# A change to a kernel

A Trainium2 kernel in raw Bass. Each change is traced through the code before it is run; then its result is given, and at the end why.

## The inputs

The reference program's inputs, by name, type and shape:

~~~text
r_items: int32 [2048]
r_users: int32 [2048]
r_history_users: int32 [2048, 100]
L0_rec_item_table: float32 [12500, 128]
L0_rec_user_table: float32 [62500, 128]
L0_rec_W1: float32 [384, 1024]
L0_rec_b1: float32 [1024]
L0_rec_g1: float32 [1024]
L0_rec_be1: float32 [1024]
L0_rec_a1: float32 [1]
L0_rec_W2: float32 [1024, 512]
L0_rec_b2: float32 [512]
L0_rec_g2: float32 [512]
L0_rec_be2: float32 [512]
L0_rec_a2: float32 [1]
L0_rec_W3: float32 [512, 1]
L0_rec_b3: float32 [1]
~~~

## The kernel

This version passes the check below. Parts that the changes do not touch are left out, as marked.

~~~python
import itertools
from contextlib import ExitStack
import concourse.bass as bass
from concourse import mybir
P = 128
F32 = mybir.dt.float32
I32 = mybir.dt.int32
ALU = mybir.AluOpType
ACT = mybir.ActivationFunctionType
AX_X = mybir.AxisListType.X
GROUP = 4
GROUPS = 4
RING = GROUP * GROUPS
# ... lines 14 to 20 stand in the diff
CHUNK = 256
FILLERS = (10, 8)
SIGNED = 6
def recommender_kernel(nc, items, users, history, item_table, user_table, W1, b1, g1, be1, a1,
                       W2, b2, g2, be2, a2, W3, b3, out):
    B, HIST = history.shape
    N_ITEM, D = item_table.shape
    N_USER = user_table.shape[0]
    D_IN, D1 = W1.shape
    D2 = W2.shape[1]
    TILES = B // P
    KX, M1, M2 = D_IN // P, D1 // P, D2 // P
# ... lines 33 to 39 stand in the diff
    Z_POOL = 1
    EARLY = 8
    LOW, HIGH = HIST // 2, HIST - MIN_SLOTS
    BINS = HIGH - LOW + 1
    LAST, LAST_ITEM = N_USER - 1, N_ITEM - 1
# ... lines 45 to 51 stand in the diff
            return ctx.enter_context(nc.sbuf_tensor(name, shape, dt))
        def sem(name):
            return ctx.enter_context(nc.semaphore(name))
        h1 = sb("h1", [P, M1, B])
        w1 = sb("w1", [P, KX, D1])
        w2 = sb("w2", [P, M1, D2])
        wide = sb("wide", [P, 4 * B])
        work = sb("work", [P, 3 * M1 * CHUNK])
        WHOSE, OUT = HIST, HIST + 2
        ROW = HIST + 4
        people = wide[:, 0:TILES * ROW].rearrange("p (t x) -> p t x", x=ROW)
        at = TILES * ROW
        own_rows = [wide[:, at + i * TILES * D:at + (i + 1) * TILES * D].rearrange("p (s d) -> p s d", d=D) for i in range(2)]
        at += 2 * TILES * D
        slot_no = wide[:, at:at + COLS]
# ... lines 67 to 82 left out
        raw = work[:, COLS:COLS + GROUP * PAIRS]
        score = work[:, COLS + GROUP * PAIRS:COLS + 2 * GROUP * PAIRS]
# ... lines 85 to 130 left out
        rows = sb("rows", [P, RING, D])
        dev_sq = rows.rearrange("p j d -> p (j d)")
        assert RING * D >= M1 * CHUNK
        prod = sb("prod", [P, GROUP, D])
# ... lines 135 to 145 left out
        both_T = sb("both_T", [P, 3 * P])
        pooled_T = sb("pooled_T", [P, P])
        ident = sb("ident", [P, P])
        mean_of1 = sb("mean_of1", [P, P])
        ones = sb("ones", [P, P])
# ... lines 151 to 156 left out
        bias3 = sb("bias3", [P, 1])
        stats1 = sb("stats1", [P, M1, TILES, 6])
# ... lines 159 to 165 stand in the diff
        shift1 = sb("shift1", [P, M1])
        scale2 = sb("scale2", [P, M2])
        shift2 = sb("shift2", [P, M2])
# ... lines 169 to 174 stand in the diff
        var2 = sb("var2", [P, TILES])
        inv2 = sb("inv2", [P, TILES])
# ... lines 177 to 179 left out
        root_dry = sb("root_dry", [P, 1])
# ... lines 181 to 183 left out
        b1c, g1c, be1c = (par[:, i * M1:(i + 1) * M1] for i in range(3))
        b2c, g2c, be2c, w3c = (par[:, 3 * M1 + i * M2:3 * M1 + (i + 1) * M2] for i in range(4))
        ps = ctx.enter_context(nc.psum_tensor("ps", [P, 8, 512], F32))
# ... lines 187 to 199 left out
        hist_sign = [ps[:, 4 + 2 * i:6 + 2 * i, :].rearrange("p a f -> p (a f)")[:, 0:n_idx // 2] for i in range(2)]
        in_bin = ps[:, 4, 0:BINS * TILES].rearrange("p (c t) -> p c t", t=TILES)
        rows_ps = ps[:, 6, 0:ROW]
        own_ps = ps[:, 7, 0:2 * D]
        filler_ps = ps[:, 7, 3 * P:4 * P]
        par_ps = ps[:, 2, 256:256 + n_par]
        pooled_ps = ps[:, 1, 0:P]
        quarter_ps = ps[:, 1, :].rearrange("p (q d) -> p q d", d=D)
        l1_ps = ps[:, 2:4, :].rearrange("p a (m b) -> p (a m) b", b=P)
# ... lines 209 to 218 stand in the diff
        weighted_ps = [ps[:, i, :] for i in (5, 6, 7, 1, 2)]
        RING_W = 5
# ... lines 221 to 237 left out
        dried = sem("dried")
# ... lines 239 to 253 left out
        par_ready = sem("par_ready")
# ... lines 255 to 257 left out
        slot_no_made = sem("slot_no_made")
# ... lines 259 to 265 left out
        arrived = sem("arrived")
        stream_over = sem("stream_over")
# ... lines 268 to 274 left out
        dotted = sem("dotted")
        scored = sem("scored")
# ... lines 277 to 284 stand in the diff
        pooled_kept = sem("pooled_kept")
        l1_done = sem("l1_done")
        l1_kept = sem("l1_kept")
        stats_done = sem("stats_done")
        passed = sem("passed")
        aggregated = sem("aggregated")
        bn_rooted = [sem(f"bn_rooted{n}") for n in (1, 2)]
        bn_step = [sem(f"bn_step{n}") for n in (1, 2)]
        bn_ready = [sem(f"bn_ready{n}") for n in (1, 2)]
        normed_act = sem("normed_act")
        normed_other = sem("normed_other")
        normed_first = sem("normed_first")
        col_step = sem("col_step")
        col_summed = sem("col_summed")
        avg_ready = sem("avg_ready")
# ... lines 300 to 305 stand in the diff
        rooted = sem("rooted")
        arg_ready = sem("arg_ready")
# ... lines 308 to 338 left out
        def hold(eng, semaphore, value):
            if not isinstance(value, int) or value > 0:
                eng.wait_ge(semaphore, value)
        def hold_apart(eng, semaphore, value):
            hold(eng, semaphore, value)
            if not isinstance(value, int):
                eng.sem_inc(passed, 1)
# ... lines 346 to 349 left out
        def chunk(c):
            return slice(spans[c][0], spans[c][0] + spans[c][1])
        def tiles_of(c):
            return range(spans[c][0] // P, (spans[c][0] + spans[c][1]) // P)
        def dev_of(c):
            return dev[c % 3][:, 0:M1 * spans[c][1]]
        def by_block(flat, m):
            return flat.rearrange("p (m b) -> p m b", m=m)
# ... lines 358 to 364 stand in the diff
            return sum(len(by_other(x)) for x in range(1, c + 1))
        block = ctx.enter_context(nc.Block())
        @block.sync
        def _(sp):
            for i, of in enumerate((users, items)):
                sp.dma_start(ids_raw[:, i * TILES:(i + 1) * TILES], of.rearrange("(p t) -> p t", t=TILES)).then_inc(ids_loaded[i], 16)
            for i in range(2):
                half = slice(i * M1, (i + 1) * M1)
                sp.dma_start(hist_raw.rearrange("p (t h) -> p t h", h=HIST)[:, half, :],
                             history.rearrange("(p t) h -> p t h", t=TILES)[:, half, :]).then_inc(hist_loaded[i], 16)
            sp.dma_start(last_row[:, :], user_table[LAST:LAST + 1, :].to_broadcast([P, D])).then_inc(last_loaded, 16)
            sp.dma_start(last_item[:, :], item_table[LAST_ITEM:LAST_ITEM + 1, :].to_broadcast([P, D])).then_inc(last_loaded, 16)
            at = 0
            for v, m in ((b1, M1), (g1, M1), (be1, M1), (b2, M2), (g2, M2), (be2, M2)):
                sp.dma_start(par_rows[at:at + m, :], v.rearrange("(m p) -> m p", p=P)).then_inc(par_loaded, 16)
                at += m
            sp.dma_start(par_rows[at:at + M2, :], W3.rearrange("(m p) a -> m (p a)", p=P)).then_inc(par_loaded, 16)
            for i, a in enumerate((a1, a2)):
                sp.dma_start(alphas[:, i:i + 1], a.rearrange("(a b) -> a b", a=1).to_broadcast([P, 1])).then_inc(alphas_loaded, 16)
            sp.dma_start(bias3[:, :], b3.rearrange("(a b) -> a b", a=1).to_broadcast([P, 1])).then_inc(alphas_loaded, 16)
            sp.dma_start(w1[:, :, :], W1.rearrange("(k p) n -> p k n", p=P)).then_inc(w1_loaded, 16)
# ... lines 386 to 472 left out
            def normalise(c):
                for k in by_other(c):
                    nc.gpsimd.tensor_scalar(h1[:, k, chunk(c)], h1[:, k, chunk(c)], scale1[:, k:k + 1],
                                            shift1[:, k:k + 1], ALU.mult, ALU.add).then_inc(normed_other, 1)
# ... lines 477 to 528 left out
        def _(dve):
# ... lines 530 to 696 left out
            def layer1_stats(t):
                dve.wait_ge(l1_kept, M1 * (t + 1))
                for m in range(M1):
                    nc.vector.bn_stats(stats1[:, m, t, :], h1[:, m, t * P:(t + 1) * P]).then_inc(stats_done, 1)
            def weigh(g, t, op, bound, feed=False, round_no=None):
                hold(dve, arrived, g * GROUP + GROUP)
                at = bass.ds((g & (GROUPS - 1)) * GROUP, GROUP)
                pair = bass.ds(g * GROUP + t * GROUP, GROUP)
# ... lines 705 to 710 left out
                nc.vector.tensor_reduce(raw[:, pair], prod[:, :, :], AX_X, ALU.add).then_inc(dotted, 1)
                if round_no is not None:
                    hand_top(col, sorted_before[t] + round_no)
                hold(dve, dotted, g + (t + 1))
                nc.vector.scalar_tensor_tensor(score[:, pair], slot_no[:, bass.ds(g * GROUP, GROUP)], bound, raw[:, pair],
                                               op, ALU.mult).then_inc(scored, 1)
                if round_no is not None:
                    cut_top(t + 1, sorted_before[t] + round_no)
                if feed:
# ... lines 720 to 735 stand in the diff
                if t:
                    begin.append(dve.snap(begin[t] + next_slots))
                if t and not last:
                    next_slots = slots_of(t + 1)
                g0, g1 = begin[t] >> 2 if t else 0, begin[t + 1] >> 2
                assert GROUP == 4
                if t:
                    hold(dve, scored, g0 + t)
# ... lines 744 to 772 left out
                if last:
                    for i in range(GROUPS):
                        weigh(group(i), t, ALU.is_ge, from_begin, True)
                        if i in (1, 2):
                            dve.wait_ge(stats_done, M1 * (t - 1))
                            for m in range((i - 1) * 4, i * 4):
# ... lines 779 to 786 stand in the diff
                    rounds = rounds_of(next_slots)
                    sorted_before.append(sorted_before[t] + rounds)
# ... lines 789 to 821 left out
                if t < TILES - 1:
                    weigh(g1, t, ALU.is_lt, ends_f[:, t + 1:t + 2])
# ... lines 824 to 852 stand in the diff
            for k in by_other(0):
                nc.vector.tensor_scalar(h1[:, k, chunk(0)], h1[:, k, chunk(0)], scale1[:, k:k + 1],
                                        shift1[:, k:k + 1], ALU.mult, ALU.add).then_inc(normed_first, 1)
            def center(c):
                w = spans[c][1]
                dve.wait_ge(avg_ready, c + 1)
                if c >= 3:
                    dve.wait_ge(dice_done, 2 * (c - 2))
                nc.vector.tensor_tensor(by_block(dev_of(c), M1), h1[:, :, chunk(c)],
                                        avg_ps[c % 2][:, 0:w].unsqueeze(1).to_broadcast([P, M1, w]),
                                        ALU.subtract).then_inc(dev_ready, 1)
            def halve_squares(c, first):
# ... lines 865 to 878 stand in the diff
                if first:
                    dve.wait_ge(normed_act, sum(M1 - len(by_other(x)) for x in range(c + 1)))
                    dve.wait_ge(normed_other, others(c))
                    if c > DIRECT:
                        dve.wait_ge(col_summed, c - DIRECT)
                    nc.vector.tensor_tensor(half, h1[:, 0:4, chunk(c)], h1[:, 4:8, chunk(c)], ALU.add).then_inc(col_step, 1)
                else:
                    dve.wait_ge(col_step, 2 * (c - DIRECT) + 1)
                    nc.vector.tensor_tensor(half[:, 0:2, :], half[:, 0:2, :], half[:, 2:4, :], ALU.add).then_inc(col_step, 1)
                    dve.wait_ge(col_step, 2 * (c - DIRECT) + 2)
                    if c > DIRECT:
                        dve.wait_ge(avg_ready, c)
                    nc.vector.tensor_tensor(col_sum[:, 0:w], half[:, 0, :], half[:, 1, :], ALU.add).then_inc(col_summed, 1)
            def scale(c):
                w = spans[c][1]
                dve.wait_ge(rooted, c + 1)
                m = M1 if c else M1 // 2
                for k in range(0, M1, m):
                    of = by_block(dev_of(c), M1)[:, k:k + m, :]
                    nc.vector.tensor_tensor(of, of, inv_ps[c % 2][:, 0:w].unsqueeze(1).to_broadcast([P, m, w]),
                                            ALU.mult).then_inc(arg_ready, 1)
            def mix(c):
                if c == 0:
                    dve.wait_ge(par_ready, 6)
                for half in (slice(0, 4), slice(4, M1)):
                    dve.wait_ge(gated, c + 2 if c else half.stop // 4)
                    nc.vector.scalar_tensor_tensor(h1[:, half, chunk(c)], by_block(dev_of(c), M1)[:, half, :], over[:, 0:1],
                                                   h1[:, half, chunk(c)], ALU.add, ALU.mult).then_inc(dice_done, 1)
            def count_chunk(c):
                at, users_at = stats_of(c)
# ... lines 909 to 925 stand in the diff
            for c in range(3, N_SPANS):
                halve_squares(c, True)
                if c + 1 < N_SPANS:
                    halve_blocks(c + 1, True)
                halve_squares(c, False)
                if c + 1 < N_SPANS:
                    halve_blocks(c + 1, False)
                count_chunk(c - 2)
                scale(c)
# ... lines 935 to 938 left out
            at, users_at = stats_of(N_SPANS - 1)
            for k in range(M2):
                dve.wait_ge(l2_kept, M2 * (N_SPANS - 1) + k + 1)
                nc.vector.bn_stats(stats2[:, k, at, :], h2[:, k, users_at]).then_inc(l2_stats_done, 1)
                dve.wait_ge(l2_stats_done, M2 * (N_SPANS - 2) + k + 1)
                nc.vector.bn_aggr(mv[:, k, :], stats2[:, k, :, :].rearrange("p t s -> p (t s)")).then_inc(bn_step[1], 1)
            dve.wait_ge(bn_rooted[1], 1)
            nc.vector.tensor_tensor(scale2[:, :], bn_r[:, 0:M2], g2c, ALU.mult).then_inc(bn_step[1], 1)
            dve.wait_ge(bn_step[1], M2 + 1)
            nc.vector.tensor_tensor(bn_m[:, 0:M2], mv[:, 0:M2, 0], scale2[:, :], ALU.mult).then_inc(bn_step[1], 1)
# ... lines 949 to 997 left out
        def _(act):
# ... lines 999 to 1012 left out
            for i, half in enumerate(halves):
                act.wait_ge(hist_fixed, i + 1)
                nc.scalar.activation(hist_low[:, half], hist_fix[:, half], ACT.Relu, scale=-1.0,
                                     bias=half_no[:, 0:1]).then_inc(keys_low, 1)
            for i, half in enumerate(halves):
                act.wait_ge(keys_low, i + 1)
                nc.scalar.activation(people[:, i * M1:(i + 1) * M1, 0:HIST],
                                     hist_low[:, half].rearrange("p (t h) -> p t h", h=HIST), ACT.Relu, scale=-1.0,
                                     bias=last_no[:, 0:1]).then_inc(keys_fixed, 1)
# ... lines 1022 to 1030 left out
            for i in range(2):
                with act.Fori(0, more_of(act, i)) as s:
                    hold(act, own_landed[i], s * 16 + (OWN_SLOTS + 1) * 16)
                    nc.scalar.activation(own_rows[i][:, bass.ds(s + OWN_SLOTS, 1), :], next_row[:, i, :], ACT.Copy).then_inc(own_moved[i], 1)
            act.wait_ge(last_loaded, 32)
# ... lines 1036 to 1046 stand in the diff
                if not isinstance(g, int):
                    g = act.snap(g).with_bounds(max_val=HIST * (t + 1) // GROUP - 1)
                hold(act, scored, g + (t + 1))
                hold(act, pair_summed, g + (GROUPS if t == TILES - 1 else 1))
                at = (g & (GROUPS - 1)) * (GROUP * D)
                pair = g * GROUP + t * GROUP
                if not isinstance(g, int):
                    at, pair = act.snap(at), act.snap(pair)
                for j in range(GROUP):
                    to = end_rows[:, j, :] if t == TILES - 1 else scaled[:, bass.ds(at + j * D, D)]
                    sc = nc.scalar.activation(to, rows_flat[:, bass.ds(at + j * D, D)], ACT.Copy,
                                              scale=score[:, bass.ds(pair + j, 1)])
                sc.then_inc(rows_free, 1)
            def scale_end(g, t):
                last = t == TILES - 1
                g = act.snap(g).with_bounds(max_val=HIST * (t + 1) // GROUP - 1)
                if last:
                    hold(act, pair_summed, g + GROUPS)
# ... lines 1065 to 1075 stand in the diff
                begin.append(end_of(act, t))
                g0, g1 = begin[t] >> 2 if t else 0, begin[t + 1] >> 2
# ... lines 1078 to 1080 left out
                nc.scalar.activation(last_scaled[:, :], last_row[:, :], ACT.Copy,
                                     scale=last_weight[:, 0:1]).then_inc(last_ready, 1)
                for i in range(GROUPS):
                    scale_rows(g0 + i, t)
                    if i == 0:
                        act.wait_ge(turned, t + 1)
                        n = 3 * P if t else 2 * P
                        nc.scalar.activation(both_T[:, 0:n], turn_ps[:, 0:n], ACT.Copy).then_inc(both_kept, 1)
                    elif t and i < 3:
                        keep_layer1(t - 1, 4 * i - 4)
                    elif i == 1:
                        keep_rows(1)
                with act.Fori(g0 + GROUPS, g1) as g:
# ... lines 1094 to 1099 stand in the diff
                act.wait_ge(pooled, t + 1)
                if t < TILES - 1:
# ... lines 1102 to 1114 stand in the diff
                    if k not in by_other(c):
                        nc.scalar.activation(h1[:, k, chunk(c)], h1[:, k, chunk(c)], ACT.Identity,
# ... lines 1117 to 1141 stand in the diff
                    act.wait_ge(arg_ready, c + 2 if c else k + 1)
                    of = dev_of(c)[:, k * n:(k + 1) * n]
                    nc.scalar.activation(of, of, ACT.Sigmoid).then_inc(gated, 1)
            def keep_layer2(c):
                w = spans[c][1]
                for k in range(M2):
# ... lines 1148 to 1165 stand in the diff
                keep_layer2(c - 2)
                take_root(c)
                if c + 2 < N_SPANS:
                    normalise(c + 2)
                open_gate(c)
            keep_layer2(N_SPANS - 2)
            keep_layer2(N_SPANS - 1)
            act.wait_ge(bn_step[1], M2)
            nc.scalar.activation(bn_r[:, 0:M2], mv[:, 0:M2, 1], ACT.Abs_reciprocal_sqrt, bias=bn_eps[:, 0:1]).then_inc(bn_rooted[1], 1)
            act.wait_ge(bn_ready[1], 1)
            def normalise_z(k, of):
                nc.scalar.activation(h2[:, k, of], h2[:, k, of], ACT.Identity, bias=shift2[:, k:k + 1],
                                     scale=scale2[:, k:k + 1]).then_inc(z_normed, 1)
# ... lines 1179 to 1186 left out
            nc.scalar.activation(inv2[:, 0:EARLY], var2[:, 0:EARLY], ACT.Abs_reciprocal_sqrt).then_inc(rooted2, 1)
# ... lines 1188 to 1194 left out
        def _(pe):
# ... lines 1196 to 1258 left out
            pe.sem_inc(pair_summed, GROUPS)
            def keep_busy(count):
                for _ in range(count):
                    nc.tensor.matmul(idle_ps, ident[:, :], ident[:, :], start=True, stop=True)
            def layer1_own(t, blocks):
                if blocks.start == 0:
                    pe.wait_ge(both_kept, t + 1)
                if t:
# ... lines 1267 to 1284 stand in the diff
                    g = pe.snap(g).with_bounds(max_val=HIST * (t + 1) // GROUP - 1)
                at = (g & (GROUPS - 1)) * (GROUP * D)
                if not isinstance(g, int) and t < TILES - 1:
                    at = pe.snap(at)
                hold(pe, rows_free, g + 1)
                if t == TILES - 1:
                    for j in range(GROUP):
                        mm = nc.tensor.matmul(pooled_ps, end_rows[:, j, :], ident[:, :], start=(first and j == 0), stop=False,
                                              skip_group_check=True)
                else:
                    mm = nc.tensor.matmul(ps[:, 1, :], ident[:, :], scaled[:, bass.ds(at, GROUP * D)], start=first, stop=False,
                                          skip_group_check=True)
# ... lines 1297 to 1303 stand in the diff
                else:
                    pe.wait_ge(end_scaled, t + 1)
                    mm = nc.tensor.matmul(quarter_ps, ident[:, :], end_rows[:, :, :], start=False, stop=False,
                                          skip_group_check=True)
                mm.then_inc(pooled, 1)
            for t in range(TILES):
# ... lines 1310 to 1321 left out
                if t:
                    pe.wait_ge(both_kept, t)
                    for q in range(GROUP):
                        nc.tensor.matmul(turn_ps[:, 2 * P:3 * P], quarters[:, q, :], ident[:, :], start=(q == 0), stop=(q == GROUP - 1),
                                         skip_group_check=True)
# ... lines 1327 to 1338 left out
                elif t + 2 < TILES:
                    place_keys(t + 2, 0)
                add_rows(g0 + 2, t)
                layer1_own(t, range(0, 4))
                add_rows(g0 + 3, t)
# ... lines 1344 to 1349 stand in the diff
                    place_keys(t + 2, 1)
                if t == TILES - 1:
# ... lines 1352 to 1357 left out
            pe.wait_ge(slot_no_made, 4)
            pe.wait_ge(l1_kept, M1 * TILES)
            def product(c, o):
                w = spans[c][1]
                if o == 0 and c >= 2:
                    pe.wait_ge(l2_kept, M2 * (c - 1))
                for k in range(M1):
                    if o == 0 and k % 4 == 0:
                        pe.wait_ge(dice_done, 2 * c + k // 4 + 1)
                    mm = nc.tensor.matmul(l2_ps[c % 2][:, o, 0:w], w2[:, k, o * P:(o + 1) * P], h1[:, k, chunk(c)],
                                          start=(k == 0), stop=(k == M1 - 1))
                if o % 2:
                    mm.then_inc(l2_done, 1)
            def average(c, blocks):
                w = spans[c][1]
                if c >= 2:
                    pe.wait_ge(dev_ready, c - 1)
                for k in blocks:
                    if k in by_other(c):
                        pe.wait_ge(normed_other if c else normed_first, (others(c - 1) if c else 0) + k - by_other(c).start + 1)
                    else:
                        pe.wait_ge(normed_act, sum(M1 - len(by_other(x)) for x in range(c)) + k + 1)
                    mm = nc.tensor.matmul(avg_ps[c % 2][:, 0:w], mean_of1[:, :], h1[:, k, chunk(c)],
                                          start=(k == 0), stop=(k == M1 - 1))
                if blocks.stop == M1:
                    mm.then_inc(avg_ready, 1)
            def average_sum(c):
                pe.wait_ge(dev_ready, c - 1)
# ... lines 1386 to 1415 stand in the diff
                    variance(c + 1)
                product(c, 1)
                if c + 2 < N_SPANS:
                    average_sum(c + 2)
                product(c, 2)
                product(c, 3)
            def turn_to_count(t):
# ... lines 1423 to 1434 left out
                for k in range(M2):
                    mm = nc.tensor.transpose(counted_ps[t % 3][:, k * P:(k + 1) * P], h2[:, k, t * P:(t + 1) * P], ident[:, :])
                mm.then_inc(z_for_count, 1)
# ... lines 1438 to 1504 left out
~~~

## The check

Each version is built for the chip and then run in the instruction-level simulator with its race detector on. The run must end, and the outputs must be finite and agree with the reference within bounds. A version can fail by a data race, a semaphore race, a deadlock, NaN or inf, wrong values, a read of memory that it has not written, or a refusal by the build. The simulator fills memory that was never written with NaN and refuses most reads of bytes that still belong to an earlier tile.

## Change 1, to the kernel above

~~~diff
--- before.py
+++ after.py
@@ -14,7 +14,7 @@
 MIN_SLOTS = 20
 FIRST_SLOTS = RING + 4 * GROUP
 TOP = 8
-END_PARTS = ((0, 2), (2, 1))
+END_SLOTS = GROUP - 1
 OWN_SLOTS = 5
 DICE_EPS = 0.001
 BN_EPS = 1e-05
@@ -33,7 +33,8 @@
     spans = [(0, P), (P, P)] + [(b, CHUNK) for b in range(CHUNK, B, CHUNK)]
     N_SPANS = len(spans)
     NARROW = 2
-    DIRECT = 4
+    DIRECT = 3
+    ROOT_D1 = 32.0
     QUARTER = 4 * P
     Z_DVE = 2
     FIRST = 2 * P
@@ -45,7 +46,7 @@
     SLOTS = TILES * HIST
     COLS = SLOTS + HIST + 2 * RING
     PAIRS = SLOTS // GROUP + TILES + 1
-    assert D == P and D_IN == 3 * P and B % CHUNK == 0 and TILES * P == B
+    assert ROOT_D1 * ROOT_D1 == D1 and D == P and D_IN == 3 * P and B % CHUNK == 0 and TILES * P == B
     assert CHUNK == 2 * P and N_USER % 2 == 0 and BINS * TILES <= 512 and 2 * TILES * TILES <= 512
     with ExitStack() as ctx:
         def sb(name, shape, dt=F32):
@@ -159,7 +160,6 @@
         stats2 = sb("stats2", [P, M2, N_SPANS - 1, 6])
         mv = sb("mv", [P, M1, 2])
         mv_end = sb("mv_end", [P, M1, 2])
-        bn_v = sb("bn_v", [P, M1])
         bn_r = sb("bn_r", [P, M1])
         bn_m = sb("bn_m", [P, M1])
         scale1 = sb("scale1", [P, M1])
@@ -169,6 +169,11 @@
         col_sum = sb("col_sum", [P, CHUNK])
         sq_sum = sb("sq_sum", [P, CHUNK])
         var_eps = sb("var_eps", [P, 1])
+        pivot = sb("pivot", [P, 3])
+        mean_sq = sb("mean_sq", [P, 2, P])
+        var_sum = sb("var_sum", [P, 2, P])
+        end_live = sb("end_live", [P, END_SLOTS])
+        end_score = sb("end_score", [P, END_SLOTS])
         bn_eps = sb("bn_eps", [P, 1])
         stats3 = sb("stats3", [P, TILES, 6])
         mv3 = sb("mv3", [P, TILES, 2])
@@ -209,10 +214,15 @@
         user_now = ps[:, 4, 0:D]
         turn_ps = ps[:, 5, 0:3 * P]
         l2_ps = [ps[:, 2 * i:2 * i + 2, :].rearrange("p a (m b) -> p (a m) b", b=CHUNK) for i in range(2)]
-        idle_ps = ps[:, 0, 0:P]
+        idle_ps = filler_ps
+        last_l1_ps = [ps[:, (2, 3, 5, 0)[m // 2], (m % 2) * P:(m % 2 + 1) * P] for m in range(M1)]
+        def l1_of(t, m):
+            return last_l1_ps[m] if t == TILES - 1 else l1_ps[:, m, :]
         avg_ps = [ps[:, 4 + 3 * i, 0:CHUNK] for i in range(2)]
         inv_ps = [ps[:, 5, i * CHUNK:(i + 1) * CHUNK] for i in range(2)]
         var_ps = ps[:, 6, 0:CHUNK]
+        sq_ps = [ps[:, 6 - 3 * c, 0:P] for c in range(2)]
+        pivot_ps = ps[:, 6, 2 * P:2 * P + M1]
         counted_ps = [ps[:, i, :] for i in range(3)]
         turned_ps = [ps[:, 3 + i, :] for i in range(2)]
         y_ps = ps[:, 0, 0:TILES]
@@ -277,8 +287,7 @@
         slot_scaled = sem("slot_scaled")
         rows_free = sem("rows_free")
         end_scaled = sem("end_scaled")
-        end_multiplied = sem("end_multiplied")
-        end_dotted = sem("end_dotted")
+        end_marked = sem("end_marked")
         end_scored = sem("end_scored")
         pair_summed = sem("pair_summed")
         pooled = sem("pooled")
@@ -300,6 +309,11 @@
         dev_ready = sem("dev_ready")
         squared = sem("squared")
         first_squared = sem("first_squared")
+        squares_summed = sem("squares_summed")
+        mean_squared = sem("mean_squared")
+        var_found = sem("var_found")
+        pivot_summed = sem("pivot_summed")
+        pivot_step = sem("pivot_step")
         sq_step = sem("sq_step")
         sq_summed = sem("sq_summed")
         var_ready = sem("var_ready")
@@ -358,7 +372,7 @@
         def stats_of(c):
             return () if c == 0 else (0, slice(0, CHUNK)) if c == 1 else (c - 1, chunk(c))
         def by_other(c):
-            return range(3, M1) if c == 0 else range(0, M1) if c in (2, 4) else range(5, M1) if c == 3 else range(M1 - 2, M1)
+            return range(0, M1) if c < 5 else range(M1 - 2, M1)
         def z_before(q):
             return 0 if q == 0 else 2 * (M2 - Z_DVE) if q == 1 else 2 * (M2 - Z_DVE) + M2 - Z_POOL + (q - 2) * M2
         def others(c):
@@ -720,16 +734,14 @@
                     nc.vector.tensor_copy(slot_idx[:, at], stream[:, bass.ds(g * GROUP + RING, GROUP)]).then_inc(idx_ready, 1)
             next_slots = slots_of(1)
             def weigh_end(g, t, bound):
-                for i, (j, n) in enumerate(END_PARTS):
-                    hold(dve, arrived, g * GROUP + (j + n))
-                    part = bass.ds(g * GROUP + (t * GROUP + j), n)
-                    nc.vector.tensor_tensor(prod[:, j:j + n, :], rows[:, bass.ds((g & (GROUPS - 1)) * GROUP + j, n), :],
-                                            user_now.unsqueeze(1).to_broadcast([P, n, D]), ALU.mult).then_inc(end_multiplied, 1)
-                    dve.wait_ge(end_multiplied, i + 1)
-                    nc.vector.tensor_reduce(raw[:, part], prod[:, j:j + n, :], AX_X, ALU.add).then_inc(end_dotted, 1)
-                    dve.wait_ge(end_dotted, i + 1)
-                    nc.vector.scalar_tensor_tensor(score[:, part], slot_no[:, bass.ds(g * GROUP + j, n)], bound, raw[:, part],
-                                                   ALU.is_lt, ALU.mult).then_inc(end_scored, 1)
+                nc.vector.tensor_scalar(end_live[:, :], slot_no[:, bass.ds(g * GROUP, END_SLOTS)], bound, None,
+                                        ALU.is_lt).then_inc(end_marked, 1)
+                dve.wait_ge(end_marked, 1)
+                for j in range(END_SLOTS):
+                    hold_apart(dve, arrived, g * GROUP + (j + 1))
+                    nc.vector.scalar_tensor_tensor(prod[:, j, :], rows[:, bass.ds((g & (GROUPS - 1)) * GROUP + j, 1), :].squeeze(1),
+                                                   end_live[:, j:j + 1], user_now, ALU.mult, ALU.mult,
+                                                   accum_out=end_score[:, j:j + 1]).then_inc(end_scored, 1)
             sorted_before = [first_rounds]
             for t in range(TILES):
                 last = t + 1 == TILES
@@ -779,8 +791,17 @@
                                 nc.vector.bn_aggr(mv[:, m, :], stats1[:, m, 0:t - 1, :].rearrange("p t s -> p (t s)")).then_inc(bn_step[0], 1)
                     layer1_stats(t - 1)
                     dve.wait_ge(stats_done, M1 * t)
+                    dve.wait_ge(bn_step[0], M1)
+                    nc.vector.memset(stats1[:, :, t - 2, 3], float((TILES - 2) * P)).then_inc(bn_step[0], 1)
+                    nc.vector.tensor_tensor(stats1[:, :, t - 2, 4], mv[:, :, 0], b1c, ALU.subtract).then_inc(bn_step[0], 1)
+                    nc.vector.tensor_scalar(stats1[:, :, t - 2, 5], mv[:, :, 1], float((TILES - 2) * P), None, ALU.mult).then_inc(bn_step[0], 1)
                     means = stats1[:, :, t - 1, :].rearrange("p m (h s) -> p m h s", s=3)[:, :, :, 1]
                     nc.vector.tensor_tensor(means, means, b1c.unsqueeze(2).to_broadcast([P, M1, 2]), ALU.subtract).then_inc(bn_step[0], 1)
+                    dve.wait_ge(pivot_summed, 1)
+                    nc.vector.tensor_reduce(pivot[:, 0:1], pivot_ps, AX_X, ALU.add).then_inc(pivot_step, 1)
+                    dve.wait_ge(pivot_step, 1)
+                    for i, by in enumerate((-1.0, -ROOT_D1)):
+                        nc.vector.tensor_scalar(pivot[:, 1 + i:2 + i], pivot[:, 0:1], by, None, ALU.mult).then_inc(pivot_step, 1)
                     with dve.Fori(GROUPS, g1 - g0) as r:
                         weigh(group(r), t, ALU.is_ge, from_begin, True)
                 elif t == 0:
@@ -824,29 +845,24 @@
                 else:
                     weigh_end(g1, t, ends_f[:, t + 1:t + 2])
             for m in range(M1):
-                if m % 4 == 0:
-                    dve.wait_ge(l1_done, 2 * (TILES - 1) + m // 4 + 1)
-                nc.vector.bn_stats(stats1[:, m, TILES - 1, :], l1_ps[:, m, :]).then_inc(stats_done, 1)
+                if m % 2 == 0:
+                    dve.wait_ge(l1_done, 2 * (TILES - 1) + m // 2 + 1)
+                nc.vector.bn_stats(stats1[:, m, TILES - 1, :], l1_of(TILES - 1, m)).then_inc(stats_done, 1)
+            n = M1 + 4
+            dve.wait_ge(bn_step[0], n)
+            joined = stats1.rearrange("p m t s -> p m (t s)")[:, :, (TILES - 3) * 6 + 3:TILES * 6]
             for m in range(M1):
                 dve.wait_ge(stats_done, M1 * (TILES - 1) + m + 1)
-                nc.vector.bn_aggr(mv_end[:, m, :], stats1[:, m, TILES - 2:TILES, :].rearrange("p t s -> p (t s)")).then_inc(bn_step[0], 1)
-            n = 2 * M1 + 1
-            dve.wait_ge(bn_step[0], n)
-            share = 2.0 / TILES
-            nc.vector.tensor_tensor(mv_end[:, :, 0], mv_end[:, :, 0], b1c, ALU.add).then_inc(bn_step[0], 1)
-            nc.vector.scalar_tensor_tensor(bn_v[:, :], mv[:, :, 1], float(TILES - 2) / 2, mv_end[:, :, 1], ALU.mult, ALU.add).then_inc(bn_step[0], 1)
+                nc.vector.bn_aggr(mv_end[:, m, :], joined[:, m, :]).then_inc(aggregated, 1)
+            dve.wait_ge(aggregated, M1)
+            nc.vector.tensor_tensor(bn_m[:, :], mv_end[:, :, 0], b1c, ALU.add).then_inc(bn_step[0], 1)
             dve.wait_ge(bn_step[0], n + 1)
-            nc.vector.tensor_tensor(bn_m[:, :], mv[:, :, 0], mv_end[:, :, 0], ALU.subtract).then_inc(bn_step[0], 1)
-            dve.wait_ge(bn_step[0], n + 3)
-            nc.vector.scalar_tensor_tensor(bn_r[:, :], bn_m[:, :], 1.0 - share, bn_m[:, :], ALU.mult, ALU.mult).then_inc(bn_step[0], 1)
-            nc.vector.scalar_tensor_tensor(bn_m[:, :], bn_m[:, :], 1.0 - share, mv_end[:, :, 0], ALU.mult, ALU.add).then_inc(bn_step[0], 1)
+            nc.vector.tensor_tensor(bn_m[:, :], bn_m[:, :], g1c, ALU.mult).then_inc(bn_step[0], 1)
+            dve.wait_ge(bn_rooted[0], 1)
+            dve.wait_ge(bn_step[0], n + 2)
+            nc.vector.tensor_tensor(bn_m[:, :], bn_m[:, :], bn_r[:, :], ALU.mult).then_inc(bn_step[0], 1)
+            nc.vector.tensor_tensor(scale1[:, :], bn_r[:, :], g1c, ALU.mult).then_inc(bn_step[0], 1)
             dve.wait_ge(bn_step[0], n + 4)
-            nc.vector.tensor_tensor(bn_v[:, :], bn_v[:, :], bn_r[:, :], ALU.add).then_inc(aggregated, 1)
-            dve.wait_ge(bn_rooted[0], 1)
-            nc.vector.tensor_tensor(scale1[:, :], bn_r[:, :], g1c, ALU.mult).then_inc(bn_step[0], 1)
-            dve.wait_ge(bn_step[0], n + 6)
-            nc.vector.tensor_tensor(bn_m[:, :], bn_m[:, :], scale1[:, :], ALU.mult).then_inc(bn_step[0], 1)
-            dve.wait_ge(bn_step[0], n + 7)
             nc.vector.tensor_tensor(shift1[:, :], be1c, bn_m[:, :], ALU.subtract).then_inc(bn_ready[0], 1)
             dve.wait_ge(l1_kept, M1 * TILES)
             dve.wait_ge(bn_ready[0], 1)
@@ -865,14 +881,19 @@
                 w = spans[c][1]
                 sq = by_block(dev_sq[:, 0:M1 * w], M1)
                 if first:
-                    dve.wait_ge(squared, c)
+                    dve.wait_ge(squared, c - 1)
                     nc.vector.tensor_tensor(sq[:, 0:4, :], sq[:, 0:4, :], sq[:, 4:8, :], ALU.add).then_inc(sq_step, 1)
                 else:
-                    dve.wait_ge(sq_step, 2 * c - 1)
+                    dve.wait_ge(sq_step, 2 * c - 3)
                     nc.vector.tensor_tensor(sq[:, 0:2, :], sq[:, 0:2, :], sq[:, 2:4, :], ALU.add).then_inc(sq_step, 1)
-                    dve.wait_ge(sq_step, 2 * c)
-                    dve.wait_ge(var_ready, c)
+                    dve.wait_ge(sq_step, 2 * c - 2)
+                    if c > 2:
+                        dve.wait_ge(var_ready, c - 2)
                     nc.vector.tensor_tensor(sq_sum[:, 0:w], sq[:, 0, :], sq[:, 1, :], ALU.add).then_inc(sq_summed, 1)
+            def find_variance(c):
+                dve.wait_ge(squares_summed, c + 1)
+                dve.wait_ge(mean_squared, c + 1)
+                nc.vector.tensor_tensor(var_sum[:, c, :], sq_ps[c], mean_sq[:, c, :], ALU.subtract).then_inc(var_found, 1)
             def halve_blocks(c, first):
                 w = spans[c][1]
                 half = by_block(col_tree[:, 0:4 * w], 4)
@@ -909,17 +930,19 @@
                 dve.wait_ge(l2_kept, M2 * (c + 1))
                 for k in range(M2):
                     nc.vector.bn_stats(stats2[:, k, at, :], h2[:, k, users_at]).then_inc(l2_stats_done, 1)
+            find_variance(0)
             center(0)
+            scale(0)
+            mix(0)
+            find_variance(1)
             center(1)
-            scale(0)
-            halve_squares(1, True)
-            halve_squares(1, False)
-            mix(0)
+            scale(1)
+            mix(1)
             center(2)
-            scale(1)
+            halve_blocks(3, True)
             halve_squares(2, True)
             halve_squares(2, False)
-            mix(1)
+            halve_blocks(3, False)
             scale(2)
             center(3)
             mix(2)
@@ -1036,11 +1059,12 @@
             act.wait_ge(plan_ready, 1)
             begin = [0]
             def keep_layer1(t, first):
-                act.wait_ge(l1_done, 2 * t + first // 4 + 1)
-                if t == TILES - 1:
-                    act.wait_ge(stats_done, M1 * t + first + 4)
+                if t < TILES - 1:
+                    act.wait_ge(l1_done, 2 * t + first // 4 + 1)
                 for m in range(first, first + 4):
-                    nc.scalar.activation(h1[:, m, t * P:(t + 1) * P], l1_ps[:, m, :], ACT.Identity,
+                    if t == TILES - 1 and m % 2 == 0:
+                        act.wait_ge(stats_done, M1 * t + m + 2)
+                    nc.scalar.activation(h1[:, m, t * P:(t + 1) * P], l1_of(t, m), ACT.Identity,
                                          bias=b1c[:, m:m + 1]).then_inc(l1_kept, 1)
             rows_flat = rows.rearrange("p s d -> p (s d)")
             def scale_rows(g, t):
@@ -1065,11 +1089,11 @@
                 else:
                     hold(act, scored, g + (t + 1))
                 at, pair = act.snap((g & (GROUPS - 1)) * (GROUP * D)), act.snap(g * GROUP + t * GROUP)
-                for j in range(sum(n for _, n in END_PARTS) if last else GROUP):
+                for j in range(END_SLOTS if last else GROUP):
                     if last:
-                        act.wait_ge(end_scored, END_PARTS.index(max(part for part in END_PARTS if part[0] <= j)) + 1)
+                        act.wait_ge(end_scored, j + 1)
                     sc = nc.scalar.activation(end_rows[:, j, :], rows_flat[:, bass.ds(at + j * D, D)], ACT.Copy,
-                                              scale=score[:, bass.ds(pair + j, 1)])
+                                              scale=end_score[:, j:j + 1] if last else score[:, bass.ds(pair + j, 1)])
                     if last or j == GROUP - 1:
                         sc.then_inc(slot_scaled if last else end_scaled, 1)
             for t in range(TILES):
@@ -1094,6 +1118,9 @@
                     scale_rows(g, t)
                 if t + 2 < TILES:
                     keep_rows(t + 2)
+                if t == TILES - 1:
+                    act.wait_ge(dried, 1)
+                    nc.scalar.activation(root_dry[:, :], ones[:, 0:1], ACT.Abs_reciprocal_sqrt)
                 scale_end(g1, t)
                 if t == 0:
                     act.wait_ge(par_ready, 2)
@@ -1102,13 +1129,11 @@
                     nc.scalar.activation(quarters[:, :, :], quarter_ps, ACT.Copy).then_inc(pooled_kept, 1)
                 else:
                     nc.scalar.activation(pooled_T[:, :], pooled_ps, ACT.Copy).then_inc(pooled_kept, 1)
-            act.wait_ge(dried, 1)
-            nc.scalar.activation(root_dry[:, :], ones[:, 0:1], ACT.Abs_reciprocal_sqrt)
             keep_layer1(TILES - 1, 0)
             keep_layer1(TILES - 1, 4)
-            act.wait_ge(aggregated, 1)
+            act.wait_ge(aggregated, M1)
             act.wait_ge(slot_no_made, 4)
-            nc.scalar.activation(bn_r[:, :], bn_v[:, :], ACT.Abs_reciprocal_sqrt, bias=bn_eps[:, 0:1], scale=2.0 / TILES).then_inc(bn_rooted[0], 1)
+            nc.scalar.activation(bn_r[:, :], mv_end[:, :, 1], ACT.Abs_reciprocal_sqrt, bias=bn_eps[:, 0:1]).then_inc(bn_rooted[0], 1)
             act.wait_ge(bn_ready[0], 1)
             def normalise(c):
                 for k in range(M1):
@@ -1117,25 +1142,35 @@
                                              bias=shift1[:, k:k + 1], scale=scale1[:, k:k + 1]).then_inc(normed_act, 1)
             def take_root(c):
                 w = spans[c][1]
-                act.wait_ge(var_ready, c + 1)
-                if c >= 2:
+                if c < 2:
+                    act.wait_ge(var_found, c + 1)
+                else:
+                    act.wait_ge(var_ready, c - 1)
                     act.wait_ge(arg_ready, c)
-                nc.scalar.activation(inv_ps[c % 2][:, 0:w], var_ps[:, 0:w], ACT.Abs_reciprocal_sqrt,
+                nc.scalar.activation(inv_ps[c % 2][:, 0:w], var_sum[:, c, :] if c < 2 else var_ps[:, 0:w], ACT.Abs_reciprocal_sqrt,
                                      bias=var_eps[:, 0:1]).then_inc(rooted, 1)
+            def square_first(c):
+                parts = M1 // 2 if c == 0 else 1
+                for i in range(parts):
+                    at = slice(i * (M1 // parts), (i + 1) * (M1 // parts))
+                    if c == 0:
+                        act.wait_ge(normed_first, at.stop)
+                    else:
+                        act.wait_ge(normed_other, others(c))
+                    nc.scalar.activation(by_block(dev_sq[:, c * M1 * P:(c + 1) * M1 * P], M1)[:, at, :], h1[:, at, chunk(c)], ACT.Square,
+                                         bias=pivot[:, 1:2]).then_inc(first_squared, 1)
+            def square_mean(c):
+                act.wait_ge(avg_ready, c + 1)
+                nc.scalar.activation(mean_sq[:, c, :], avg_ps[c][:, 0:P], ACT.Square, bias=pivot[:, 2:3],
+                                     scale=ROOT_D1).then_inc(mean_squared, 1)
             def square(c):
-                if c > 1:
-                    act.wait_ge(sq_summed, c - 1)
-                elif c:
-                    act.wait_ge(var_ready, 1)
+                if c > 2:
+                    act.wait_ge(sq_summed, c - 2)
                 else:
-                    act.wait_ge(stream_over, 1)
+                    act.wait_ge(squares_summed, 2)
                 act.wait_ge(dev_ready, c + 1)
                 n = M1 * spans[c][1]
-                if c:
-                    nc.scalar.activation(dev_sq[:, 0:n], dev_of(c), ACT.Square).then_inc(squared, 1)
-                else:
-                    for half in (slice(0, n // 2), slice(n // 2, n)):
-                        nc.scalar.activation(dev_sq[:, half], dev_of(c)[:, half], ACT.Square).then_inc(first_squared, 1)
+                nc.scalar.activation(dev_sq[:, 0:n], dev_of(c), ACT.Square).then_inc(squared, 1)
             def open_gate(c):
                 n = M1 * spans[c][1] // (1 if c else 2)
                 for k in range(1 if c else 2):
@@ -1148,18 +1183,19 @@
                     act.wait_ge(l2_done, 2 * c + k // 2 + 1)
                     nc.scalar.activation(h2[:, k, chunk(c)], l2_ps[c % 2][:, k, 0:w], ACT.Identity,
                                          bias=b2c[:, k:k + 1], scale=rest[:, 0:1]).then_inc(l2_kept, 1)
-            normalise(0)
-            normalise(1)
-            square(0)
-            normalise(3)
+            act.wait_ge(stream_over, 1)
+            act.wait_ge(pivot_step, 3)
+            square_first(0)
+            square_mean(0)
             take_root(0)
-            square(1)
+            square_first(1)
             open_gate(0)
+            square_mean(1)
             take_root(1)
+            open_gate(1)
             square(2)
-            open_gate(1)
+            keep_layer2(0)
             take_root(2)
-            keep_layer2(0)
             open_gate(2)
             for c in range(3, N_SPANS):
                 square(c)
@@ -1267,18 +1303,18 @@
                     pe.wait_ge(l1_kept, M1 * (t - 1) + blocks.stop)
                 for m in blocks:
                     for k, of in ((0, P), (2, 0)):
-                        nc.tensor.matmul(l1_ps[:, m, :], w1[:, k, m * P:(m + 1) * P], both_T[:, of:of + P],
-                                         start=(k == 0 and m == blocks.start), stop=False, skip_group_check=True)
+                        nc.tensor.matmul(l1_of(t, m), w1[:, k, m * P:(m + 1) * P], both_T[:, of:of + P],
+                                         start=(k == 0 and (m == blocks.start or t == TILES - 1 and m % 2 == 0)), stop=False, skip_group_check=True)
             def layer1_pooled(t):
                 if t == TILES - 1:
                     pe.wait_ge(pooled_kept, t + 1)
                 else:
                     pe.wait_ge(both_kept, t + 2)
                 for m in range(M1):
-                    mm = nc.tensor.matmul(l1_ps[:, m, :], w1[:, 1, m * P:(m + 1) * P],
+                    mm = nc.tensor.matmul(l1_of(t, m), w1[:, 1, m * P:(m + 1) * P],
                                           pooled_T[:, :] if t == TILES - 1 else both_T[:, 2 * P:3 * P],
                                           start=False, stop=True, skip_group_check=True)
-                    if m % 4 == 3:
+                    if m % 4 == 3 or (t == TILES - 1 and m % 2):
                         mm.then_inc(l1_done, 1)
             def add_rows(g, t, first=False):
                 if not isinstance(g, int):
@@ -1297,7 +1333,7 @@
                 mm.then_inc(pair_summed, 1)
             def add_end(t):
                 if t == TILES - 1:
-                    for j in range(sum(n for _, n in END_PARTS)):
+                    for j in range(END_SLOTS):
                         pe.wait_ge(slot_scaled, j + 1)
                         mm = nc.tensor.matmul(pooled_ps, end_rows[:, j, :], ident[:, :], start=False, stop=False,
                                               skip_group_check=True)
@@ -1344,6 +1380,10 @@
                 if t == 0:
                     place_keys(2, 0)
                 layer1_own(t, range(4, M1))
+                if t == TILES - 1:
+                    pe.wait_ge(slot_no_made, 4)
+                    pe.wait_ge(par_ready, 1)
+                    nc.tensor.matmul(pivot_ps, mean_of1[:, :], be1c, start=True, stop=True).then_inc(pivot_summed, 1)
                 with pe.Fori(g0 + GROUPS, g1) as g:
                     add_rows(g, t)
                 if t + 2 < TILES:
@@ -1386,30 +1426,38 @@
                 pe.wait_ge(col_summed, c - DIRECT + 1)
                 nc.tensor.matmul(avg_ps[c % 2][:, 0:spans[c][1]], mean_of1[:, :], col_sum[:, 0:spans[c][1]],
                                  start=True, stop=True).then_inc(avg_ready, 1)
+            def sum_squares(c, blocks):
+                for k in blocks:
+                    if c == 0 and k % 2 == 0 or k == 0:
+                        pe.wait_ge(first_squared, k // 2 + 1 if c == 0 else M1 // 2 + 1)
+                    mm = nc.tensor.matmul(sq_ps[c], ones[:, :], dev_sq[:, (c * M1 + k) * P:(c * M1 + k + 1) * P],
+                                          start=(k == 0), stop=(k == M1 - 1))
+                if blocks.stop == M1:
+                    mm.then_inc(squares_summed, 1)
             def variance(c):
                 w = spans[c][1]
-                if c:
-                    pe.wait_ge(rooted, c)
-                    pe.wait_ge(sq_summed, c)
-                    mm = nc.tensor.matmul(var_ps[:, 0:w], ones[:, :], sq_sum[:, 0:w], start=True, stop=True)
-                else:
-                    for k in range(M1):
-                        if k % 4 == 0:
-                            pe.wait_ge(first_squared, k // 4 + 1)
-                        mm = nc.tensor.matmul(var_ps[:, 0:w], ones[:, :], dev_sq[:, k * w:(k + 1) * w],
-                                              start=(k == 0), stop=(k == M1 - 1))
-                mm.then_inc(var_ready, 1)
-            average(0, range(M1))
+                pe.wait_ge(rooted, c)
+                pe.wait_ge(sq_summed, c - 1)
+                nc.tensor.matmul(var_ps[:, 0:w], ones[:, :], sq_sum[:, 0:w], start=True, stop=True).then_inc(var_ready, 1)
+            average(0, range(0, 4))
+            sum_squares(0, range(0, 2))
+            average(0, range(4, 6))
+            sum_squares(0, range(2, 4))
+            average(0, range(6, M1))
+            sum_squares(0, range(4, M1))
             average(1, range(M1))
-            variance(0)
+            sum_squares(1, range(M1))
+            product(0, 0)
             average(2, range(M1))
-            average(3, range(M1))
-            variance(1)
-            for o in range(M2):
+            for o in range(1, M2):
                 product(0, o)
+            product(1, 0)
             variance(2)
-            for o in range(M2):
-                product(1, o)
+            product(1, 1)
+            pe.wait_ge(var_found, 2)
+            product(1, 2)
+            average_sum(3)
+            product(1, 3)
             for c in range(2, N_SPANS):
                 product(c, 0)
                 if c + 1 < N_SPANS:
~~~

### Trace

1. Inventory, in diff order.
   - Constants: `END_SLOTS` = 3, `DIRECT` 4→3, `ROOT_D1` = 32 with an assert.
   - SBUF: `bn_v` goes; `pivot`, `mean_sq`, `var_sum`, `end_live`, `end_score` come.
   - PSUM: `idle_ps` moves to bank 7; `last_l1_ps` uses banks 2, 3, 5, 0; `sq_ps` uses banks 6 and 3; `pivot_ps` is bank 6, columns 256 up.
   - Semaphores: two end semaphores are replaced by `end_marked`; five are added for squares and pivot.
   - `by_other`: all blocks for c < 5.
   - DVE: `weigh_end` is fused; batch statistics are joined through spare `stats1` fields; pivot is reduced; statistics are read through `l1_of`; `halve_squares` counts shift; `find_variance` is new; the early chunk order changes.
   - ACT: `keep_layer1` waits, `end_score` scale, moved root table warm-up, new squares, new order.
   - PE: `l1_of` targets, start flags, more `l1_done`, pivot matmul, `sum_squares`, new product order.

2. `weigh_end`. `end_live` is written by `tensor_scalar`, then `dve.wait_ge(end_marked, 1)`. Three fused instructions wait for `arrived` g*4+1, +2, +3, and each raises `end_scored`. ACT waits `j + 1` and reads `end_score[:, j:j+1]`. The function runs once, for the last tile, so absolute counts 1..3 fit. The operands are rows and `end_live` in SBUF and `user_now` in PSUM: one PSUM tensor, which is legal.

3. Joined statistics. The slice starts at (TILES-3)*6+3 and stops at TILES*6, which is 15 fields or five triples: one synthetic, two of tile TILES-2, two of tile TILES-1. The synthetic triple is count (TILES-2)*P, mean minus b1, and variance times count. `bn_step[0]` collects 8 aggregations, 3 synthetic writes and 1 means update, so 12 = `M1 + 4`. Then 13 and 14 are followed by two more to reach 16, and `n + 4` = 16 covers the product before `shift1`. The overwritten half-record of tile t-2 was already read by `bn_aggr`, covered by `bn_step[0]` ≥ 8. The count agrees.

4. Variance arithmetic. Pivot column 1 is minus the average, column 2 is minus 32 times it. The mean square is (32*avg - 32*pivot)², equal to 1024*(avg-pivot)². `ones` sums the squares, if it holds 1.0 as before, and `var_sum` is the difference at the scale the old sum had. The `ones` fill is left out, and its use by the old `variance` is unchanged in kind.

5. Early chunk counts. `square_first(0)` raises `first_squared` four times on `normed_first` 2, 4, 6, 8; PE waits 1, 2, 3, 4, then 5 for chunk 1. `squares_summed` reaches 1 and 2. For c = 2, `squared` ≥ 1, `sq_step` 1 and 2, and `sq_summed` 1 feed `variance(2)`; `take_root(2)` waits `var_ready` ≥ 1. For c = 3 these become 2, 3, 4 and 2. They match.

6. Can the early order lock? `average_sum(3)` follows `product(1, 2)`, which needs `dice_done` 4 from `mix(1)`, issued before `center(2)`. `center(3)` needs `avg_ready` 4, but DVE has already issued both `halve_blocks(3, ...)` and `scale(2)`. `take_root(2)` follows `keep_layer2(0)`, whose `l2_done` 2 comes from `product(0, 3)`, before `product(1, 0)`. No cycle appears here.

7. Banks after layer 1. `product(0, 0)` writes bank 0 after `pe.wait_ge(l1_kept, M1 * TILES)`, so blocks 6 and 7 are read. `product(1, 2)` writes bank 3, where `sq_ps[1]` lies; `pe.wait_ge(var_found, 2)` stands before it. Bank 6 changes from `sq_ps[0]` to `var_ps` behind `rooted` ≥ 2. These close.

8. Start flags of the last tile. Blocks 0, 2, 4, 6 start banks 2, 3, 5, 0. Blocks 1, 3, 5, 7 do not start and find cleared bits, since the Trainium skill's PSUM page says a starting matmul clears bits over the whole bank. `l1_done` rises at m = 1, 3, 5, 7, and DVE waits 2*(TILES-1)+1 to +4. This is sound within the tile.

9. Entry to the last tile. The ordinary view is `l1_ps = ps[:, 2:4, :]` with blocks of 128: blocks 0 to 3 lie in bank 2, blocks 4 to 7 in bank 3. The new view puts blocks 2 and 3 of the last tile in bank 3, columns 0:256. Question: what protects tile TILES-2's blocks 4 and 5, in those same columns?

10. PE runs `layer1_own(t, range(0, 4))` with t = TILES-1. Its wait is `pe.wait_ge(l1_kept, M1 * (t - 1) + blocks.stop)`, which is 8*(TILES-2)+4. Tiles 0..TILES-3 give 8*(TILES-2), so the threshold is met when ACT has kept only blocks 0 to 3 of tile TILES-2. That guards bank 2 alone. The matmul for m = 2, k = 0 then writes bank 3 with start true.

11. ACT's side: in the last tile's loop, i = 1 does `scale_rows(g0 + 1)` then `keep_layer1(t - 1, 0)`; i = 2 does `scale_rows(g0 + 2)` then `keep_layer1(t - 1, 4)`, which reads `l1_ps[:, 4..7, :]` in bank 3. Does another PE wait cover this read? `add_rows(g0 + 2, t)` comes just before `layer1_own` and waits `rows_free` ≥ g0+3. That is raised by `scale_rows(g0 + 2)`, which precedes the keep on ACT. `add_rows(g0 + 3, t)`, whose `rows_free` would cover the keep, stands after `layer1_own`. `both_kept` t+1 is raised at i = 0, earlier still. Some PE lines before are left out, but the printed guards all fall before the keep.

12. Consequence: once `rows_free` reaches g0+3, ACT reads bank 3 blocks 4..7 while PE writes blocks 2 and 3 over blocks 4 and 5. Both touch identical columns and nothing orders them. The Trainium skill's PSUM page also makes two engines in one bank and quadrant a collision. In the old code the first half stayed in bank 2, so the same wait sufficed.

13. Second half: blocks 4 to 7 go to banks 5 and 0 after `l1_kept` 8*(TILES-1). `turn_ps` in bank 5 was copied before `both_kept` t+1. `idle_ps` leaving bank 0 frees it. Those places close on the printed lines; `filler_ps` users in bank 7 are partly left out.

14. Forecast: the counts, algebra and early-chunk order hold. The unordered overlap in bank 3 at the last tile's first layer-1 half comes first, and a race detector should report it whatever the timing. Wrong values would be only a later effect.

Verdict before the run: it fails with a data race (chance of passing: 7 in 100).

### Result

The version failed with a data race.

~~~text
PsumBankConflict: PSUM bank conflict (core 0): PE WRITE(ps) and the earlier Activation READ(ps) both use PSUM bank 3, partitions 0-31, and nothing orders them: the earlier instruction is Activation instruction #694 and engine PE is only synchronized with Activation instructions through #690.
Prior Instruction I-14479 : ACT Activation out=[dt.float32@h1_set+16128:[[16384, 128], [1, 128]]] in=[dt.float32@ps_set+1920:[[4096, 128], [1, 128]], dt.float32@par_set+7:[[40, 128], [1, 1]], 1, 0] func=ActivationFunctionType.Identity  update:S[l1_kept]++1
Current Instruction I-18151 :  PE Matmult out=[dt.float32@ps_set+1536:[[4096, 128], [1, 128]]] in=[dt.float32@both_T_set+128:[[384, 128], [1, 128]], dt.float32@w1_set+256:[[3072, 128], [1, 128]]] start_tensor_calc=True stop_tensor_calc=False tile_size=(128, 128) tile_position=(0, 0) 
~~~

## Trying a fix

Steps 10 to 12 found this. `ps_set+1920` is block 7 of tile TILES-2, read by `keep_layer1(t - 1, 4)` (`par_set+7`); `ps_set+1536` with `w1_set+256` is the last tile's m = 2 matmul. Its bank-3 write needs `l1_kept` at M1 * t, not just `blocks.stop` more.

~~~diff
--- before.py
+++ after.py
@@ -1301,5 +1301,5 @@
                     pe.wait_ge(both_kept, t + 1)
                 if t:
-                    pe.wait_ge(l1_kept, M1 * (t - 1) + blocks.stop)
+                    pe.wait_ge(l1_kept, M1 * (t - 1) + (M1 if t == TILES - 1 else blocks.stop))
                 for m in blocks:
                     for k, of in ((0, P), (2, 0)):
~~~

The last tile's first half now waits for all eight keeps of the tile before, so both banks are free. The ACT keeps need `add_rows(g0 + 1, t)` and `layer1_pooled(t - 1)`; the first precedes this wait, the second likely does, so no cycle is expected. Tiles before the last keep their counts. Remaining risk lies in faults hidden so far: the early `dried` wait, `filler_ps` in bank 7, and the new early chunks. Chance of passing: 72 in 100.

The patched version failed with a data race.

~~~text
RaceCondition: Single-core race (core 0)
READ(work) without proper synchronization with prior op WRITE(work) which is DVE instruction #1083, but this READ is only synchronized with DVE instructions through #1082.
Prior Instruction I-7287 : DVE TensorTensor wait:S[avg_ready]>=1 out=[dt.float32@work_set:[[6144, 128], [1, 1024]]] in=[dt.float32@h1_set:[[16384, 128], [2048, 8], [1, 128]], dt.float32@ps_set+2048:[[4096, 128], [0, 8], [1, 128]]] op=AluOpType.subtract  update:S[dev_ready]++1
Current Instruction I-7289 : DVE TensorTensor wait:S[rooted]>=1 out=[dt.float32@work_set:[[6144, 128], [1, 512]]] in=[dt.float32@work_set:[[6144, 128], [1, 512]], dt.float32@ps_set+2560:[[4096, 128], [0, 4], [1, 128]]] op=AluOpType.mult  update:S[arg_ready]++1
~~~

### A second try, on top of the first

The bank-3 report is gone; a fault it hid now shows. I-7287 is `center(0)`: it subtracts `avg_ps[0]` (`ps_set+2048`) and writes `work_set`, DVE #1083. I-7289 is the first half of `scale(0)`, which multiplies those bytes by `inv_ps[0]` (`ps_set+2560`) after only `rooted` ≥ 1. Formerly `take_root(0)` followed a square of the deviations, which needed `dev_ready`. The change takes the root from `var_found`, raised by `find_variance(0)`, the instruction just before `center(0)`, so DVE is ordered only through #1082. `scale(1)` has the same gap behind `center(1)`. `scale` must wait for `dev_ready` at c + 1 when c < 2. From c = 2 on, `squared`, `sq_summed`, `var_ready` and `rooted` carry that order. One line in `scale` serves both chunks, before any read.

~~~diff
--- before.py
+++ after.py
@@ -913,4 +913,6 @@
             def scale(c):
                 w = spans[c][1]
+                if c < 2:
+                    dve.wait_ge(dev_ready, c + 1)
                 dve.wait_ge(rooted, c + 1)
                 m = M1 if c else M1 // 2
~~~

`center(0)` and `center(1)` raise `dev_ready` to 1 and 2 just before the matching `scale`, and no later `center` stands in between, so the counts are exact and no cycle can form. `mix` inherits the order through this wait. The tensors and counts of later chunks stay as they were. A further hidden fault in the reordered early chunks or the left-out lines is the remaining risk. Chance of passing: 77 in 100.

The patched version passed the check.

The pass confirms that the bank-3 overlap and both early reads of `dev_of(c)` are ordered, and that the wait moved earlier causes no deadlock; the patched version was not run on a chip. Both faults are cured. The first hunk orders slightly more than needed: blocks 0 and 1 lie in bank 2, where the old count sufficed, so their overlap with the keeps of blocks 4 to 7 is given up. A full wait at m = 2 would do. The first try's "the second likely does" guessed at left-out lines. The `scale(1)` half of the second hunk was not tested alone.

## Why change 1 failed

The rule of step 12 decides the first fault: one bank and quadrant, even at disjoint columns, needs an order between two engines. Overlapping in time, a chip would raise `PSUM_COLLISION` and mostly give the reader wrong data. Formerly blocks 0 to 3 shared bank 2. The second rule is the Trainium skill's VectorE page's: the pipeline drain does not make a same-engine read after a write safe; the squares' wait used to order it.

The trace in hindsight. The forecast of the first failure was right, and steps 9 to 12 decided it.

Step 14 is false where it says "the counts, algebra and early-chunk order hold". The counts match, but the early-chunk order lacked a wait between `center` and `scale`; the second run showed this for chunk 0, and the printed lines show the same gap for chunk 1. Step 6 looked for a lock in that order, not for a missing data order.

Steps 4, 11 and 13 rest partly on left-out lines. The patched version passed, so the check found no conflict over `filler_ps` in bank 7.

To carry over. When output blocks are reassigned to other PSUM banks, check for each block that its first write is ordered after every earlier access by another engine to the same bank and quadrants. When a chain of semaphores gets a new source, check which earlier accesses it used to order, those of the same engine included.
